# A change to a kernel

A Trainium2 kernel in raw Bass for eight cores. Each change is traced through the code before it is run; then its result is given, and at the end why.

## The inputs

From the reference program:

~~~python
kernel_name = 'mk_prb_d1_jaxref_1024_d9d627'
~~~

The reference program's inputs, by name, type and shape, before any split over the cores:

~~~text
L0_attn_x: float32 [16, 2048, 1024]
L0_attn_Wqkv: float32 [1024, 3072]
L0_attn_bqkv: float32 [3072]
L0_attn_Wproj: float32 [1024, 1024]
L0_attn_bproj: float32 [1024]
L0_attn_mapping: int32 [4096]
L0_ffn_w_gate: float32 [2816, 1024]
L0_ffn_w_up: float32 [2816, 1024]
L0_ffn_w_down: float32 [1024, 2816]
~~~

## The kernel

This version passes the check below. Parts that the changes do not touch are left out, as marked.

~~~python
import numpy as np
import ml_dtypes
import concourse.bass as bass
import concourse.mybir as mybir
from concourse.bass_utils import run_bass_kernel_spmd
from concourse.bass_core_rust import IndirectOffsetOnAxis
from contextlib import ExitStack
F32 = mybir.dt.float32
BF16 = mybir.dt.bfloat16
FP16 = mybir.dt.float16
I32 = mybir.dt.int32
U16 = mybir.dt.uint16
# ... lines 13 to 16 left out
SEQ = 2048
D = 1024
NT = SEQ // 128
NSEQ = 2
NTT = NSEQ * NT
# ... lines 22 to 24 left out
FI = 2816
NKC = D // 128
NIC = FI // 128
SCALE = 0.125
NSEG = 8
PB = [9, 9, 4]
OFFB = [0, 9, 18]
HU = 128 * PB[0]
NB = HU // 16
FD = 128 * OFFB[2]
# ... lines 35 to 50 left out
CHUNKS = []
# ... lines 52 to 57 left out
NCH = len(CHUNKS)
NWD = 3 * NKC
NPRO = 11
CHUNK_END = [min(NCH, NPRO + ((j + 1) * (NCH - NPRO) + 27) // (NTT - 4)) for j in range(NTT)]
LATE = [(k, r) for r in range(OFFB[2], NIC) for k in ("g", "u")] + [("d", r) for r in range(0, NKC, 2)]
NLATE = len(LATE)
LATE_AT = [2 + 3 * c for c in range(NLATE)]
NSHORT = 20
def unit_order():
    units, n, held = [], 0, list(range(NSHORT))
    for t in range(NTT):
        units += [(t, p, n, False) for p in range(2 if t < NSHORT else 3)]
        n += 1
        if t >= NSHORT:
# ... lines 72 to 76 left out
UNITS = unit_order()
NU = len(UNITS)
NG = UNITS[-1][2] + 1
FIRST_OF = [next(i for i, e in enumerate(UNITS) if e[0] == t) for t in range(NTT)]
LAST_OF = [max(i for i, e in enumerate(UNITS) if e[0] == t and not e[3]) for t in range(NTT)]
G_START = [next(i for i, e in enumerate(UNITS) if e[2] == n) for n in range(NG)]
G_LAST = [max(i for i, e in enumerate(UNITS) if e[2] == n) for n in range(NG)]
G_TILE = [UNITS[i][0] for i in G_LAST]
G_HELD = [UNITS[i][3] for i in G_LAST]
COL = [sum(len(UCH[e[1]]) for e in UNITS[:i]) for i in range(NU + 1)]
HELD_AT = [i for i, e in enumerate(UNITS) if e[3]]
LAG = 4
def slot_chunks(j):
    return list(range(CHUNK_END[j - 1] if j else NPRO, CHUNK_END[j]))
MORE = [("kt", 1, hp) for hp in range(HP)] + [("v", 1, kt, oc) for kt in range(4) for oc in range(2)]
# ... lines 92 to 103 left out
def fill_order():
    order = [("kt", 0, hp) for hp in range(HP)]
    order += [("q", 0, f) for f in range(4)]
    order += [("v", 0, kt, oc) for kt in range(4) for oc in range(2)]
    for j in range(NTT + 2):
        if j >= 2:
            order += [("p", j - 2, oc) for oc in range(2)]
        pair = j // 2 + 1
        if pair < NT:
# ... lines 113 to 122 left out
FILL = fill_order()
# ... lines 124 to 128 left out
    def inc(self, inst, n=1):
        inst.then_inc(self.h, n)
        self.v += n
        return self.v
def build_nc():
    nc = bass.Bass("TRN2", target_bir_lowering=False)
    xin = nc.dram_tensor("xin", [NSEQ * SEQ, D], F32, kind="ExternalInput").ap()
    Wqkv = nc.dram_tensor("Wqkv", [D, I3], F32, kind="ExternalInput").ap()
    Wproj = nc.dram_tensor("Wproj", [D, D], F32, kind="ExternalInput").ap()
    bvp = nc.dram_tensor("bvp", [2, D], F32, kind="ExternalInput").ap()
    bqk = nc.dram_tensor("bqk", [128, 2 * NKC], F32, kind="ExternalInput").ap()
    midx = nc.dram_tensor("midx", [128, 20], I32, kind="ExternalInput").ap()
    mseg = nc.dram_tensor("mseg", [1, 32], I32, kind="ExternalInput").ap()
    mrow = nc.dram_tensor("mrow", [2, D], I32, kind="ExternalInput").ap()
    wg = nc.dram_tensor("wg", [FI, D], F32, kind="ExternalInput").ap()
    wu = nc.dram_tensor("wu", [FI, D], F32, kind="ExternalInput").ap()
    wd = nc.dram_tensor("wd", [D, FI], F32, kind="ExternalInput").ap()
    ident_in = nc.dram_tensor("ident_in", [128, 128], BF16, kind="ExternalInput").ap()
    sel_in = nc.dram_tensor("sel_in", [128, 384], BF16, kind="ExternalInput").ap()
# ... lines 148 to 154 stand in the diff
    vd = [nc.dram_tensor(f"vd{s}", [(NSEG + 1) * 64, VW], BF16, kind="Internal").ap() for s in range(NSEQ)]
    BASE = 16512
    O_W0 = BASE
    O_W1 = O_W0 + 36864
    O_D = O_W1 + 36864
    O_L = O_D + 36864
    O_Q = O_L + 24576
    O_P = O_Q + 16384
    O_R = O_P + 16384
    O_END = 229344
    class Region:
        def __init__(self, start, end):
            self.at, self.end = start, end
        def place(self, name, shape, dt):
            n = 1
            for d in shape[1:]:
                n *= d
# ... lines 172 to 176 left out
    r0 = Region(O_W0, O_W1)
    wgT = [r0.place("wgT0", [128, NKC, HU], BF16)]
    wuT = [r0.place("wuT0", [128, NKC, HU], BF16)]
    r1 = Region(O_W1, O_D)
    wgT.append(r1.place("wgT1", [128, NKC, HU], BF16))
    wuT.append(r1.place("wuT1", [128, NKC, HU], BF16))
    wdT = Region(O_D, O_L).place("wdT", [128, OFFB[2], D], BF16)
# ... lines 184 to 210 left out
    po = [rl.place(f"po{i}", [128, D], F32) for i in range(2)]
# ... lines 212 to 226 left out
    rows = rr.place("rows", [128, D], BF16)
# ... lines 228 to 256 left out
    lrow = rq.place("lrow", [128, D], F32)
# ... lines 258 to 268 left out
    pp = [rb.place(f"pp{i}", [128, D], F32) for i in range(2)]
# ... lines 270 to 273 left out
    with ExitStack() as st:
        psb = lambda n, s, d: st.enter_context(nc.psum_tensor(n, s, d))
        mksem = lambda n: Sem(st.enter_context(nc.semaphore(n)))
# ... lines 277 to 282 left out
        psD = [acc[0][:], acc[1][:]]
# ... lines 284 to 286 left out
        ld_ix, ld_sg, ld_c, ld_mr = mksem("ld_ix"), mksem("ld_sg"), mksem("ld_c"), mksem("ld_mr")
        ld_row, ld_wk, ld_wv, ld_wq, ld_wp = [mksem("ld_" + n) for n in ("row", "wk", "wv", "wq", "wp")]
        ix_ok, sg_int, sg_ok, sg_ps, kv_ix = [mksem(n) for n in ("ix_ok", "sg_int", "sg_ok", "sg_ps", "kv_ix")]
        zero_ok, mk_f, mk_ok, vst_ok = [mksem(n) for n in ("zero_ok", "mk_f", "mk_ok", "vst_ok")]
        xk_ld = [mksem(f"xk_ld{i}") for i in range(NKT)]
        xq_ld = [mksem(f"xq_ld{i}") for i in range(4)]
        xg_ld = [mksem(f"xg_ld{i}") for i in range(2)]
        ln_bn, ln_ag, ln_e, ln_p, ln_rs, ln_ap = [mksem("ln_" + n) for n in ("bn", "ag", "e", "p", "rs", "ap")]
        turn_pe, turn_ev = mksem("turn_pe"), mksem("turn_ev")
        fill_pe, fill_ev = mksem("fill_pe"), mksem("fill_ev")
        kt_st = [mksem(f"kt_st{i}") for i in range(2)]
        v_st = [mksem(f"v_st{i}") for i in range(4)]
        z_st = mksem("z_st")
        p_st = [mksem(f"p_st{i}") for i in range(2)]
        k_ld = [mksem(f"k_ld{i}") for i in range(2)]
        v_ld = [mksem(f"v_ld{i}") for i in range(3)]
        s_pe, s_max, s_sub, s_exp = [mksem("s_" + n) for n in ("pe", "max", "sub", "exp")]
        pv_pe, pv_eps, pv_rcp, pv_ev = [mksem("pv_" + n) for n in ("pe", "eps", "rcp", "ev")]
        w_ld = [mksem(f"w_ld{i}") for i in range(3)]
        w_am, w_sc, w_rc, w_v, w_k, w_vh, w_rnd, w_out = [
            mksem("w_" + n) for n in ("am", "sc", "rc", "v", "k", "vh", "rnd", "out")]
# ... lines 308 to 316 stand in the diff
        xqh = [mksem(f"xqh{i}") for i in range(2)]
        l_ld, l_am, l_sc, l_rc, l_v, l_k, l_vh, l_rnd, l_out, l_tr = [
            mksem("l_" + n) for n in ("ld", "am", "sc", "rc", "v", "k", "vh", "rnd", "out", "tr")]
        gate_done, up_done, down_u = mksem("gate_done"), mksem("up_done"), mksem("down_u")
        silu_ev, copy_ev, h_k, h_vh = mksem("silu_ev"), mksem("copy_ev"), mksem("h_k"), mksem("h_vh")
        x_bn, x_ag, x_e, x_p, x_rs, x_n = [mksem("x_" + n) for n in ("bn", "ag", "e", "p", "rs", "n")]
        x_am, x_sc, x_rc, x_v, x_k, x_vh, x_rnd, x_out = [
# ... lines 324 to 334 stand in the diff
                return xgk[e[1] % 4]
            return xgk[4 + e[1]] if e[1] < 4 else xg[e[1] % 2]
        def value_store(seq, kt, oc):
            return 8 * seq + 2 * kt + oc
        v_stored = lambda seq: 16 * 2 * (seq + 1)
# ... lines 340 to 346 stand in the diff
                            z_st.inc(sync.dma_start(out=kd[seq][NSEG * 128:, :], in_=kzero[:]), 16)
                            for oc in range(2):
                                z_st.inc(sync.dma_start(out=vd[seq][NSEG * 64:, 520 * oc:520 * (oc + 1)],
                                                        in_=vst[0][0:64, :, :].rearrange("p h e -> p (h e)")), 16)
                    if c < NCH:
                        kind, r, c0, cw = CHUNKS[c]
                        src = {"d": wd, "g": wg, "u": wu}[kind]
                        if c >= 3:
                            sync.wait_ge(w_k.h, c - 2)
# ... lines 356 to 363 stand in the diff
                            w_tr[b % 2].inc(sync.dma_start(
                                out=wdq_dram[128 * r:128 * (r + 1), c0:c0 + cw],
                                in_=wc[b % 2][:, 0:cw].bitcast(BF16)), 16)
                        else:
                            dst = (wgT if kind == "g" else wuT)[r // PB[0]]
                            if b == NWD:
                                sync.wait_ge(ln_ap.h, NORM[("k", NKT - 1)] + 1)
                                sync.wait_ge(kt_st[0].h, 32)
                                sync.wait_ge(kt_st[1].h, 32)
                                sync.wait_ge(z_st.h, 96)
                            if b == NWD + 2 * PB[0]:
                                sync.wait_ge(fill_pe.h, FILL[("v", 1, 3, 1)] + 1)
                                for i in range(4):
                                    sync.wait_ge(v_st[i].h, v_stored(1))
                            w_tr[b % 2].inc(sync.dma_start_transpose(
                                out=dst[:, :, 128 * (r % PB[0]):128 * (r % PB[0] + 1)],
                                in_=wc[b % 2][:].bitcast(BF16)), 16)
                    if c in (NCH - 1, NCH + 1):
# ... lines 382 to 387 stand in the diff
                        sync.wait_ge(fill_pe.h, FILL[("q", NT - 2, 3)] + 1)
# ... lines 389 to 417 stand in the diff
                        sync.wait_ge(h_out.h, u + 1)
                        if u >= 4:
                            sync.wait_ge(down_u.h, u - 3)
                        hqt[u % 4].inc(sync.dma_start_transpose(
                            out=hqT[u % 4][:, 0:PB[p], :], in_=hc[u % 2][:, 0:128 * PB[p]].bitcast(BF16)), 16)
                    for t in range(2, NTT):
                        if s == FIRST_OF[t - 1]:
                            sync.wait_ge(x_out.h, t + 1)
                            sync.wait_ge(up_done.h, COL[LAST_OF[t - 2] + 1])
                            if t - 2 < NSHORT:
# ... lines 428 to 447 stand in the diff
                                sync.wait_ge(p_st[0].h, 16 * (NTT // 2))
                                sync.wait_ge(p_st[1].h, 16 * (NTT // 2))
                            sync.wait_ge(l_out.h, c + 1)
                            if kind == "d":
                                for i in range(2):
                                    l_tr.inc(sync.dma_start_transpose(
                                        out=wdL[:, :, 128 * (r + i):128 * (r + i + 1)],
                                        in_=lc[:, 512 * i:512 * (i + 1)].bitcast(BF16)), 16)
                            else:
                                l_tr.inc(sync.dma_start_transpose(
                                    out=(wgT if kind == "g" else wuT)[2][:, :, 128 * (r - OFFB[2]):128 * (r - OFFB[2] + 1)],
                                    in_=lc[:].bitcast(BF16)), 16)
                    for t in range(NSHORT):
                        if s == FIRST_OF[t] + 1:
# ... lines 462 to 477 stand in the diff
                            sync.wait_ge(xq_st[t % 2].h, 16 * (t // 2 + 1))
                            if i < 2:
                                sync.wait_ge(l_k.h, NLATE)
                            else:
# ... lines 482 to 489 stand in the diff
                    if e[0] == "k":
                        t = e[1]
                        col = 20 * (t // 4) + 16 + t % 4
                        if t >= 4:
                            pool.wait_ge(ln_ap.h, NORM[("k", t - 4)] + 1)
                        xk_ld[t].inc(pool.indirect_dma_start(
                            xgk[t % 4][:], None, xin[:, :], IndirectOffsetOnAxis(xidx[:, col:col + 1], 0)), 16)
                    else:
                        q = e[1]
                        col = 20 * (q // NT) + q % NT
                        if q >= 6:
                            pool.wait_ge(ln_ap.h, NORM[("q", q - 2)] + 1)
                        ld = xq_ld[q] if q < 4 else xg_ld[q % 2]
                        ld.inc(pool.indirect_dma_start(
                            raw_x(e)[:], None, xin[:, :], IndirectOffsetOnAxis(xidx[:, col:col + 1], 0)), 16)
                def gather_k(j):
                    seq, jj = j // NT, j % NT
# ... lines 507 to 512 left out
                def gather_v(j):
                    seq, jj = j // NT, j % NT
                    if j >= 3:
                        pool.wait_ge(pv_pe.h, j - 2)
# ... lines 517 to 519 left out
                def norm_scale(e):
# ... lines 521 to 525 left out
                    ln_e.inc(pool.tensor_scalar(o[:, 2:3], mv[:, 13:14], 1e-5, None, ALU.add))
# ... lines 527 to 530 left out
                def x_scale(t):
# ... lines 532 to 535 left out
                    x_e.inc(pool.tensor_scalar(o[:, 2:3], mv[:, 13:14], 1e-5, None, ALU.add))
# ... lines 537 to 590 left out
                for j in range(NTT):
                    if j + 1 < NTT:
                        if j + 1 == NT:
                            for i in range(2):
                                pool.wait_ge(kt_st[i].h, 32)
                            for i in range(4):
                                pool.wait_ge(v_st[i].h, v_stored(1))
                        pool.wait_ge(s_max.h, j + 1)
                        gather_k(j + 1)
                        if j >= 1:
                            pool.wait_ge(pv_pe.h, j)
                        gather_v(j + 1)
                    if j < 2:
                        for e in normed_in(j):
                            norm_scale(e)
                    if j + 7 < NTT:
                        gather_x(("q", j + 7))
                    if j >= 2:
                        for e in normed_in(j):
                            norm_scale(e)
                    if j == NTT - 4:
# ... lines 612 to 627 stand in the diff
                    n, t = TURN[e], NORM[e]
                    pe.wait_ge(ln_ap.h, t + 1)
                    if n >= 1:
                        pe.wait_ge(turn_ev.h, n)
                    m = None
                    for c in range(NKC):
                        m = pe.transpose(psT[:, 128 * c:128 * (c + 1)], xn[t % 2][:, 128 * c:128 * (c + 1)], ident[:])
                    assert turn_pe.v == n
                    turn_pe.inc(m)
                def turn_a(j):
                    n = TURN[("a", j)]
                    pe.wait_ge(pv_ev.h, j + 1)
                    pe.wait_ge(turn_ev.h, n)
                    m = None
                    for c in range(NKC):
                        m = pe.transpose(psT[:, 128 * c:128 * (c + 1)], atk[j % 2][:, 128 * c:128 * (c + 1)], ident[:])
                    assert turn_pe.v == n
                    turn_pe.inc(m)
                def bank(n):
                    if n >= 2:
                        pe.wait_ge(fill_ev.h, n - 1)
                    assert fill_pe.v == n, (fill_pe.v, n)
                    return acc[n % 2]
                def keys(seq, hp):
# ... lines 652 to 655 left out
                    a = bank(FILL[("kt", seq, hp)])
# ... lines 657 to 660 left out
                    fill_pe.inc(m)
                def values(seq, kt, oc):
                    if seq == 0 and kt == 0 and oc == 0:
# ... lines 664 to 666 left out
                    a = bank(FILL[("v", seq, kt, oc)])
                    pe.matmul(a[:], sel[:, 256:384], rows[:, 512 * oc:512 * (oc + 1)], start=True, stop=False)
                    m = None
                    for k in range(NKC):
                        m = pe.matmul(a[:], xnTk[seq][:, k, 128 * kt:128 * (kt + 1)],
                                      Wv_sb[:, k, 512 * oc:512 * (oc + 1)], start=False, stop=(k == NKC - 1))
                    fill_pe.inc(m)
                def queries(pair, f):
# ... lines 675 to 678 left out
                    a = bank(FILL[("q", pair, f)])
# ... lines 680 to 685 left out
                    fill_pe.inc(m)
                def scores(j):
                    b, pair = j % 2, j // 2
                    pe.wait_ge(k_ld[b].h, 32 * (j // 2 + 1))
                    pe.wait_ge(fill_ev.h, FILL[("q", pair, 3)] + 1)
# ... lines 691 to 696 left out
                    mask = rows[:, 64 * (j % NT):64 * (j % NT) + 64].rearrange("p q -> p () q").broadcast_to((128, HP, 64))
# ... lines 698 to 709 left out
                def weigh(j):
# ... lines 711 to 724 left out
                    pv_pe.inc(m)
                def project(j, oc):
                    if j == 0 and oc == 0:
                        pe.wait_ge(ld_wp.h, 16 * NKC)
                    if oc == 0:
                        pe.wait_ge(turn_ev.h, TURN[("a", j)] + 1)
                    a = bank(FILL[("p", j, oc)])
                    pe.matmul(a[:], sel[:, 128:256], rows[:, 512 * oc:512 * (oc + 1)], start=True, stop=False)
                    m = None
                    for c in range(NKC):
                        m = pe.matmul(a[:], atT[j % 2][:, c, :], Wp_sb[:, c, 512 * oc:512 * (oc + 1)],
                                      start=False, stop=(c == NKC - 1))
                    fill_pe.inc(m)
# ... lines 738 to 760 left out
                for j in range(NTT + 1):
# ... lines 762 to 771 left out
                    if pair < NT:
# ... lines 773 to 781 left out
                for s in range(NU + LAG):
                    if s < NU:
# ... lines 784 to 792 left out
                        if s == 0:
                            pe.wait_ge(w_tr[0].h, moved(NWD + 2 * PB[0] - 2))
                            pe.wait_ge(w_tr[1].h, moved(NWD + 2 * PB[0] - 1))
                        if s == 1:
                            pe.wait_ge(w_tr[0].h, moved(NCH - 2))
                            pe.wait_ge(w_tr[1].h, moved(NCH - 1))
                        if s == LAST_OF[NSHORT]:
# ... lines 800 to 809 left out
                            for k in range(NKC):
                                m = pe.matmul(psG[g % 3][:, 0:iw], xq[:, k, :], wgT[p][:, k, i0:i0 + iw],
                                              start=(k == 0), stop=(k == NKC - 1))
                            gate_done.inc(m)
                            if g >= 3:
                                pe.wait_ge(copy_ev.h, g - 2)
                            elif g == 0:
                                pe.wait_ge(pv_ev.h, NTT)
                            for k in range(NKC):
                                m = pe.matmul(psV[g % 3][:, 0:iw], xq[:, k, :], wuT[p][:, k, i0:i0 + iw],
                                              start=(k == 0), stop=(k == NKC - 1))
                            up_done.inc(m)
                            if g == 0:
                                project(NTT - 1, 0)
                                project(NTT - 1, 1)
                    u = s - LAG
                    if u >= 0:
# ... lines 827 to 833 stand in the diff
                        m = None
                        for oc in range(2):
                            for k in range(PB[p]):
                                wrows = wdL[:, k, 512 * oc:512 * (oc + 1)] if p == 2 else \
                                    wdT[:, OFFB[p] + k, 512 * oc:512 * (oc + 1)]
                                m = pe.matmul(psD[oc], hqT[u % 4][:, k, :], wrows,
                                              start=(u == G_START[n] and k == 0),
                                              stop=(u == G_LAST[n] and k == PB[p] - 1))
                        down_u.inc(m)
            @blk.scalar
            def _(act):
                def quant(c):
                    cw = CHUNKS[c][3]
                    act.wait_ge(w_v.h, c + 1)
                    w_k.inc(act.activation(wki[:, 0:cw], wrow[c % 3][:, 0:cw], AF.Copy, scale=QS14, bias=-0.5))
                    act.wait_ge(w_k.h, c + 1)
                    if c >= 2:
                        act.wait_ge(w_tr[c % 2].h, moved(c - 2))
# ... lines 852 to 860 left out
                def untwist_x(e):
                    n, t = TURN[e], e[1]
                    if e[0] == "k":
                        dst = xnTk[t // 4][:, :, 128 * (t % 4):128 * (t % 4 + 1)]
                    else:
                        dst = xnT[(t // 2) % 2][:, :, 128 * (t % 2):128 * (t % 2 + 1)]
                        if t >= 4:
                            act.wait_ge(fill_pe.h, FILL[("q", t // 2 - 2, 3)] + 1)
                    act.wait_ge(turn_pe.h, n + 1)
                    assert turn_ev.v == n
                    turn_ev.inc(act.copy(dst, psT[:].rearrange("p (c t) -> p c t", t=128)))
                def untwist_a(j):
                    n = TURN[("a", j)]
                    act.wait_ge(turn_pe.h, n + 1)
                    if j >= 2:
                        act.wait_ge(fill_pe.h, FILL[("p", j - 2, 1)] + 1)
                    assert turn_ev.v == n
                    turn_ev.inc(act.copy(atT[j % 2][:], psT[:].rearrange("p (c t) -> p c t", t=128)))
                def key_out(seq, hp):
                    n = FILL[("kt", seq, hp)]
                    act.wait_ge(fill_pe.h, n + 1)
# ... lines 882 to 892 left out
                def value_out(seq, kt, oc):
                    n, i = FILL[("v", seq, kt, oc)], value_store(seq, kt, oc)
                    act.wait_ge(fill_pe.h, n + 1)
# ... lines 896 to 898 left out
                    fill_ev.inc(act.copy(vst[i % 4][:, :, 0:64], h64(acc[n % 2][:])))
                    act.wait_ge(fill_ev.h, n + 1)
                    v_st[i % 4].inc(act.dma_start(
                        out=vd[seq][128 * kt:128 * (kt + 1), 520 * oc:520 * (oc + 1)],
                        in_=vst[i % 4][:].rearrange("p h e -> p (h e)")), 16)
                def query_out(pair, f):
                    n = FILL[("q", pair, f)]
                    act.wait_ge(fill_pe.h, n + 1)
                    if f == 0 and pair >= 2:
                        act.wait_ge(s_pe.h, 2 * (pair - 1))
                    assert fill_ev.v == n
                    act.activation(QT[pair % 2][:, 2 * f, :], acc[n % 2][:, 0:256], AF.Identity,
                                   bias=bq_sb[:, 2 * f:2 * f + 1], scale=1.0)
                    fill_ev.inc(act.activation(QT[pair % 2][:, 2 * f + 1, :], acc[n % 2][:, 256:512], AF.Identity,
                                               bias=bq_sb[:, 2 * f + 1:2 * f + 2], scale=1.0))
                def exponent(j):
                    act.wait_ge(s_sub.h, j + 1)
                    if j >= 2:
                        act.wait_ge(pv_pe.h, j - 1)
                    s_exp.inc(act.activation(sexp[j % 2][:], ssub[:], AF.Exp, scale=SCALE))
                def project_out(j):
                    for oc in range(2):
                        n = FILL[("p", j, oc)]
                        act.wait_ge(fill_pe.h, n + 1)
                        if j >= 2 and oc == 0:
                            act.wait_ge(p_st[j % 2].h, 16 * (j // 2))
# ... lines 925 to 931 stand in the diff
                                           bias=xr[t % 2][:, 1:2], scale=xr[t % 2][:, 0:1]))
                def x_cells(t):
                    act.wait_ge(x_v.h, t + 1)
                    x_k.inc(act.activation(xki[:], xb[t % 2][:], AF.Copy, scale=QS14, bias=-0.5))
                def x_centres(t):
                    act.wait_ge(x_k.h, t + 1)
                    if t >= 2:
                        act.wait_ge(xqt[t % 2].h, 16 * (t // 2))
                    x_vh.inc(act.activation(xc[t % 2][:].bitcast(FP16), xki[:], AF.Copy, scale=C_MUL, bias=C_ADD))
                ld_ix.inc(act.dma_start(out=mix[:], in_=midx[:, :]), 16)
                ld_sg.inc(act.dma_start(out=sgi[:], in_=mseg[:, :]), 16)
                ld_c.inc(act.dma_start(out=ident[:], in_=ident_in[:, :]), 16)
                ld_c.inc(act.dma_start(out=sel[:], in_=sel_in[:, :]), 16)
                ld_c.inc(act.dma_start(out=onesr[:], in_=ones_in[:, :]), 16)
                ld_c.inc(act.dma_start(out=iota[:], in_=iota_in[:, :]), 16)
                ld_mr.inc(act.dma_start(out=mri[:], in_=mrow[:, :]), 16)
                ld_c.inc(act.dma_start(out=bq_sb[:], in_=bqk[:, :]), 16)
# ... lines 949 to 998 left out
                for j in range(NTT + 1):
# ... lines 1000 to 1013 left out
                        quant(now[0])
                    pair = j // 2 + 1
                    if pair < NT:
                        query_out(pair, 2 * (j % 2))
                        query_out(pair, 2 * (j % 2) + 1)
                    for e in more_fills(j):
                        if e[0] == "kt":
                            key_out(e[1], e[2])
                        else:
                            value_out(e[1], e[2], e[3])
                    if j >= 1:
                        untwist_a(j - 1)
                    if j == NTT - 4:
                        x_norm(0)
                    if j == NTT - 2:
                        x_cells(0)
                        x_centres(0)
                        x_norm(1)
# ... lines 1032 to 1038 stand in the diff
                    hw = 128 * PB[UNITS[u][1]] if hq_now else 0
                    if hq_now:
                        act.wait_ge(h_v.h, u + 1)
                        h_k.inc(act.activation(hki[:, 0:hw], sg[u % 2][:, 0:hw], AF.Copy, scale=QS14, bias=-0.5))
                    for t in xt:
                        x_cells(t)
                    if hq_now:
                        act.wait_ge(h_k.h, u + 1)
                        if u >= 2:
                            act.wait_ge(hqt[(u - 2) % 4].h, 16 * ((u - 2) // 4 + 1))
                        elif u == 0:
                            act.wait_ge(w_tr[0].h, moved(NCH - 2))
                            act.wait_ge(w_tr[1].h, moved(NCH - 1))
                        h_vh.inc(act.activation(hc[u % 2][:, 0:hw].bitcast(FP16), hki[:, 0:hw], AF.Copy,
                                                scale=C_MUL, bias=C_ADD))
                    for t in xt:
                        x_centres(t)
                    for c in range(NLATE):
                        if s == LATE_AT[c] + 2:
                            act.wait_ge(l_v.h, c + 1)
                            l_k.inc(act.activation(lki[:], lrow[:], AF.Copy, scale=QS14, bias=-0.5))
                            act.wait_ge(l_k.h, c + 1)
# ... lines 1061 to 1066 stand in the diff
                            act.wait_ge(gate_done.h, g + 1)
                            silu_ev.inc(act.activation(sg[s % 2][:, i0:i0 + iw], psG[g % 3][:, 0:iw], AF.Silu))
                            act.wait_ge(up_done.h, g + 1)
                            if c == 0 and s >= 2:
                                act.wait_ge(h_mul.h, s - 1)
                            copy_ev.inc(act.copy(su[s % 2][:, i0:i0 + iw], psV[g % 3][:, 0:iw]))
                            if g == 0:
                                project_out(NTT - 1)
                    for t in range(2, NTT):
                        if s == FIRST_OF[t - 2]:
                            x_norm(t)
            @blk.vector
            def _(dve):
                def w_absmax(c):
                    cw = CHUNKS[c][3]
                    dve.wait_ge(w_ld[c % 3].h, 16 * (c // 3 + 1))
                    w_am.inc(dve.tensor_reduce(wam[:, 0:cw // 16], blocks(wrow[c % 3][:, 0:cw]), AX.X, ALU.max,
                                               apply_absolute_value=True))
# ... lines 1085 to 1098 left out
                def w_round(c):
                    b = wc[c % 2][:, 0:CHUNKS[c][3]]
                    dve.wait_ge(w_vh.h, c + 1)
                    w_rnd.inc(dve.tensor_scalar(b, b, GRID, GRID, ALU.add, ALU.subtract))
# ... lines 1103 to 1146 left out
                def weight_sum(j):
                    dve.wait_ge(pv_pe.h, j + 1)
# ... lines 1149 to 1181 left out
                def x_round(t):
                    b = xc[t % 2][:]
                    dve.wait_ge(x_vh.h, t + 1)
                    x_rnd.inc(dve.tensor_scalar(b, b, GRID, GRID, ALU.add, ALU.subtract))
# ... lines 1186 to 1190 left out
                def l_pre(c):
                    dve.wait_ge(l_ld.h, 16 * (c + 1))
                    l_am.inc(dve.tensor_reduce(lam[:], blocks(lrow[:]), AX.X, ALU.max, apply_absolute_value=True))
# ... lines 1194 to 1197 left out
                def l_divide(c):
                    dve.wait_ge(l_rc.h, c + 1)
                    l_v.inc(dve.tensor_tensor(blocks(lrow[:]), blocks(lrow[:]), spread(lrc[:], 64), ALU.mult))
                def l_post(c):
                    dve.wait_ge(l_vh.h, c + 1)
                    l_rnd.inc(dve.tensor_scalar(lc[:], lc[:], GRID, GRID, ALU.add, ALU.subtract))
# ... lines 1204 to 1207 left out
                ix_ok.inc(dve.tensor_scalar(xidx[:, 0:20], mix[:], 2047.0, 0.0, ALU.min, ALU.add))
                ix_ok.inc(dve.tensor_scalar(xidx[:, 20:40], mix[:], 2047.0, 2048.0, ALU.min, ALU.add))
# ... lines 1210 to 1222 left out
                mk_f.inc(dve.tensor_scalar(mrf[:], mri[:], -2047.0, 0.0, ALU.add, ALU.max))
# ... lines 1224 to 1229 left out
                kv_ix.inc(dve.tensor_scalar(kgi[:], psS[:, 0:32], 128.0, iota[:, 0:1], ALU.mult, ALU.add))
                sgp = psS[:, 0:32].rearrange("p (j h) -> p j h", h=2)
                kv_ix.inc(dve.tensor_scalar(vgi[0:64, :], sgp[0:64, :, 0], 64.0, iota[0:64, 1:2], ALU.mult, ALU.add))
                kv_ix.inc(dve.tensor_scalar(vgi[64:128, :], sgp[64:128, :, 1], 64.0, iota[64:128, 1:2],
                                            ALU.mult, ALU.add))
# ... lines 1235 to 1242 left out
                for j in range(NTT + 1):
# ... lines 1244 to 1276 left out
                    if j < NTT and now and now[-1] == NCH - 1:
                        left = True
                    elif left:
                        w_round(NCH - 1)
                        w_rescale(NCH - 1)
                        left = False
                    if j == NTT - 4:
                        x_stats(0)
                        x_aggr(0)
                    if j == NTT - 3:
                        x_pre(0)
                    if j == NTT - 2:
                        x_stats(1)
                        x_aggr(1)
                    if j == NTT - 1:
                        x_round(0)
                        x_rescale(0)
                        x_pre(1)
# ... lines 1295 to 1311 stand in the diff
                    u = s - 1
                    b = s - 2
                    pre = 0 <= u < NU
                    post = 0 <= b < NU
                    xt = [t for t in range(2, NTT) if s == FIRST_OF[t - 2]]
                    xr_ = [t for t in range(2, NTT) if s == FIRST_OF[t - 1]]
                    if pre:
                        nb = 8 * PB[UNITS[u][1]]
                        h = sg[u % 2][:, 0:16 * nb]
                        dve.wait_ge(silu_ev.h, COL[u + 1])
                        dve.wait_ge(copy_ev.h, COL[u + 1])
                        h_mul.inc(dve.tensor_mul(h, h, su[u % 2][:, 0:16 * nb]))
                    if post:
                        nw = 8 * PB[UNITS[b][1]]
                        w = hc[b % 2][:, 0:16 * nw]
                        dve.wait_ge(h_vh.h, b + 1)
                        h_rnd.inc(dve.tensor_scalar(w, w, GRID, GRID, ALU.add, ALU.subtract))
# ... lines 1329 to 1353 left out
                    for c in range(NLATE):
                        if s == LATE_AT[c]:
                            l_pre(c)
                        if s == LATE_AT[c] + 1:
                            l_divide(c)
                        if s == LATE_AT[c] + 2:
# ... lines 1360 to 1368 left out
def kernel(L0_attn_x, L0_attn_Wqkv, L0_attn_bqkv, L0_attn_Wproj, L0_attn_bproj,
           L0_attn_mapping, L0_ffn_w_gate, L0_ffn_w_up, L0_ffn_w_down):
    x = np.ascontiguousarray(np.asarray(L0_attn_x, dtype=np.float32).reshape(16 * SEQ, D))
    bqkv = np.asarray(L0_attn_bqkv, np.float32)
    bproj = np.asarray(L0_attn_bproj, np.float32)
    mapping = np.asarray(L0_attn_mapping, np.int32)[0:SEQ]
    p = np.arange(128)
    consts = dict(
# ... lines 1377 to 1383 left out
        wg=np.ascontiguousarray(np.asarray(L0_ffn_w_gate, np.float32)),
        wu=np.ascontiguousarray(np.asarray(L0_ffn_w_up, np.float32)),
        wd=np.ascontiguousarray(np.asarray(L0_ffn_w_down, np.float32)),
# ... lines 1387 to 1393 left out
    for c in range(8):
        m = dict(consts)
        m["xin"] = np.ascontiguousarray(x[c * NSEQ * SEQ:(c + 1) * NSEQ * SEQ, :])
# ... lines 1397 to 1399 left out
    return np.concatenate(outs, axis=0).reshape(16, SEQ, D)
~~~

## The check

Each version is built for the chip and then run in the instruction-level simulator with its race detector on. The run must end, and the outputs must be finite and agree with the reference within bounds. A version can fail by a data race, a semaphore race, a deadlock, NaN or inf, wrong values, a read of memory that it has not written, or a refusal by the build. The simulator fills memory that was never written with NaN and refuses most reads of bytes that still belong to an earlier tile.

## Change 1, to the kernel above

~~~diff
--- before.py
+++ after.py
@@ -148,7 +148,6 @@
     ones_in = nc.dram_tensor("ones_in", [1, 128], BF16, kind="ExternalInput").ap()
     iota_in = nc.dram_tensor("iota_in", [128, 2], F32, kind="ExternalInput").ap()
     out = nc.dram_tensor("out", [NSEQ * SEQ, D], F32, kind="ExternalOutput").ap()
-    partial_dram = nc.dram_tensor("partial_dram", [NSEQ * SEQ, D], F32, kind="Internal").ap()
     wdq_dram = nc.dram_tensor("wdq_dram", [D, FD], BF16, kind="Internal").ap()
     xq_dram = nc.dram_tensor("xq_dram", [NSHORT * 128, D], BF16, kind="Internal").ap()
     kd = [nc.dram_tensor(f"kd{s}", [(NSEG + 1) * 128, 512], BF16, kind="Internal").ap() for s in range(NSEQ)]
@@ -308,9 +307,8 @@
         w_tr = [mksem(f"w_tr{i}") for i in range(2)]
         wd_tr = mksem("wd_tr")
         xld = [mksem(f"xld{i}") for i in range(2)]
-        pld = [mksem(f"pld{i}") for i in range(2)]
-        padd = [mksem(f"padd{i}") for i in range(2)]
-        ost = [mksem(f"ost{i}") for i in range(2)]
+        x_add = [mksem(f"x_add{i}") for i in range(2)]
+        o_add = [mksem(f"o_add{i}") for i in range(2)]
         xqt = [mksem(f"xqt{i}") for i in range(2)]
         hqt = [mksem(f"hqt{i}") for i in range(4)]
         xq_st = [mksem(f"xq_st{i}") for i in range(2)]
@@ -324,11 +322,10 @@
             mksem("x_" + n) for n in ("am", "sc", "rc", "v", "k", "vh", "rnd", "out")]
         h_mul, h_am, h_sc, h_rc, h_v, h_rnd, h_out = [
             mksem("h_" + n) for n in ("mul", "am", "sc", "rc", "v", "rnd", "out")]
-        resid = mksem("resid")
+        down_ev = mksem("down_ev")
         late_trs = [0]
         for _k, _r in LATE:
             late_trs.append(late_trs[-1] + (2 if _k == "d" else 1))
-        add_count = [sum(1 for m in range(n + 1) if m % 2 == n % 2 and not G_HELD[m]) for n in range(NG)]
         moved = lambda c: 16 * (c // 2 + 1)
         def raw_x(e):
             if e[0] == "k":
@@ -340,7 +337,7 @@
         with nc.Block() as blk:
             @blk.sync
             def _(sync):
-                for c in range(NCH + 2):
+                for c in range(NCH + 3):
                     if c == 3:
                         sync.wait_ge(vst_ok.h, 1)
                         for seq in range(NSEQ):
@@ -356,8 +353,8 @@
                         w_ld[c % 3].inc(sync.dma_start(
                             out=wrow[c % 3][:, 0:cw],
                             in_=src[128 * r:128 * (r + 1), c0:c0 + cw]), 16)
-                    if c >= 2:
-                        b = c - 2
+                    if c >= 3:
+                        b = c - 3
                         kind, r, c0, cw = CHUNKS[b]
                         sync.wait_ge(w_out.h, b + 1)
                         if kind == "d":
@@ -382,6 +379,25 @@
                         t = (c - (NCH - 1)) // 2
                         sync.wait_ge(ln_ap.h, len(NORM))
                         xld[t].inc(sync.dma_start(out=xb[t][:], in_=xin[128 * t:128 * (t + 1), :]), 16)
+                def turn_wd(r0, r1):
+                    for r in range(r0, r1):
+                        wd_tr.inc(sync.dma_start_transpose(
+                            out=wdT[:, :, 128 * r:128 * (r + 1)],
+                            in_=wdq_dram[128 * r:128 * (r + 1), :]), 16)
+                def late_load(c):
+                    kind, r = LATE[c]
+                    if c == 0:
+                        sync.wait_ge(fill_pe.h, FILL[("q", NT - 1, 3)] + 1)
+                    else:
+                        sync.wait_ge(l_k.h, c)
+                    if kind == "d":
+                        l_ld.inc(sync.dma_start(
+                            out=lrow[:].rearrange("p (a c) -> p a c", a=2),
+                            in_=wd[128 * r:128 * (r + 2), FD:FI].rearrange("(a p) c -> p a c", p=128)), 16)
+                    else:
+                        l_ld.inc(sync.dma_start(
+                            out=lrow[:], in_=(wg if kind == "g" else wu)[128 * r:128 * (r + 1), :]), 16)
+                late_load(0)
                 for t in range(2):
                     sync.wait_ge(x_out.h, t + 1)
                     if t == 0:
@@ -389,29 +405,19 @@
                     xqt[t].inc(sync.dma_start_transpose(out=xqT[t][:], in_=xc[t][:].bitcast(BF16)), 16)
                     sync.wait_ge(x_k.h, t + 1)
                     xld[t].inc(sync.dma_start(out=xb[t][:], in_=xin[128 * (t + 2):128 * (t + 3), :]), 16)
-                sync.wait_ge(w_tr[0].h, moved(NWD - 2))
-                sync.wait_ge(w_tr[1].h, moved(NWD - 1))
-                sync.wait_ge(pv_pe.h, NTT)
-                for r in range(NKC):
-                    wd_tr.inc(sync.dma_start_transpose(
-                        out=wdT[:, :, 128 * r:128 * (r + 1)],
-                        in_=wdq_dram[128 * r:128 * (r + 1), :]), 16)
+                    if t == 0:
+                        sync.wait_ge(w_tr[0].h, moved(NWD - 2))
+                        sync.wait_ge(w_tr[1].h, moved(NWD - 1))
+                        sync.wait_ge(pv_pe.h, NTT)
+                        turn_wd(0, 2)
+                turn_wd(2, 5)
                 sync.wait_ge(w_tr[0].h, moved(NCH - 2))
                 sync.wait_ge(w_tr[1].h, moved(NCH - 1))
-                for r in range(2):
-                    sync.wait_ge(p_st[r].h, 16)
-                    pld[r].inc(sync.dma_start(out=pp[r][:], in_=partial_dram[128 * r:128 * (r + 1), :]), 16)
-                for s in range(0, NU + 7):
+                for s in range(0, NU + 2):
                     for t in range(4, NTT):
                         if s == FIRST_OF[t - 3] + 1:
                             sync.wait_ge(x_k.h, t - 1)
                             xld[t % 2].inc(sync.dma_start(out=xb[t % 2][:], in_=xin[128 * t:128 * (t + 1), :]), 16)
-                    for n in range(NG):
-                        if s == G_LAST[n] + LAG + 1:
-                            t = G_TILE[n]
-                            dst = partial_dram if t < NSHORT and not G_HELD[n] else out
-                            sync.wait_ge(resid.h, 2 * (n + 1))
-                            ost[n % 2].inc(sync.dma_start(out=dst[128 * t:128 * (t + 1), :], in_=pp[n % 2][:]), 16)
                     u = s - 2
                     if 0 <= u < NU:
                         p = UNITS[u][1]
@@ -428,20 +434,12 @@
                                 sync.wait_ge(xq_st[t % 2].h, 16 * (t // 2))
                             xqt[t % 2].inc(sync.dma_start_transpose(out=xqT[t % 2][:],
                                                                     in_=xc[t % 2][:].bitcast(BF16)), 16)
+                    if s == 2:
+                        turn_wd(5, NKC)
                     for c in range(NLATE):
                         kind, r = LATE[c]
-                        if s == LATE_AT[c] - 1:
-                            if c == 0:
-                                sync.wait_ge(fill_pe.h, FILL[("q", NT - 1, 3)] + 1)
-                            else:
-                                sync.wait_ge(l_k.h, c)
-                            if kind == "d":
-                                l_ld.inc(sync.dma_start(
-                                    out=lrow[:].rearrange("p (a c) -> p a c", a=2),
-                                    in_=wd[128 * r:128 * (r + 2), FD:FI].rearrange("(a p) c -> p a c", p=128)), 16)
-                            else:
-                                l_ld.inc(sync.dma_start(
-                                    out=lrow[:], in_=(wg if kind == "g" else wu)[128 * r:128 * (r + 1), :]), 16)
+                        if c >= 1 and s == LATE_AT[c] - 1:
+                            late_load(c)
                         if s == LATE_AT[c] + 3:
                             if c == 0:
                                 sync.wait_ge(fill_ev.h, len(FILL))
@@ -462,16 +460,6 @@
                             sync.wait_ge(xqt[t % 2].h, 16 * (t // 2 + 1))
                             xq_st[t % 2].inc(sync.dma_start(out=xq_dram[128 * t:128 * (t + 1), :],
                                                             in_=xqT[t % 2][:].rearrange("p k c -> p (k c)")), 16)
-                    for n in range(2, NG):
-                        if s == G_LAST[n - 2] + LAG + 2:
-                            t = G_TILE[n]
-                            sync.wait_ge(ost[n % 2].h, 16 * (n // 2))
-                            if G_HELD[n]:
-                                sync.wait_ge(ost[t % 2].h, 16 * (t // 2 + 1))
-                            else:
-                                sync.wait_ge(p_st[t % 2].h, 16 * (t // 2 + 1))
-                            pld[n % 2].inc(sync.dma_start(out=pp[n % 2][:],
-                                                          in_=partial_dram[128 * t:128 * (t + 1), :]), 16)
                     for i, u in enumerate(HELD_AT):
                         if s == u - 2:
                             t = UNITS[u][0]
@@ -482,8 +470,8 @@
                                 sync.wait_ge(up_done.h, COL[HELD_AT[i - 2] + 1])
                             xqh[i % 2].inc(sync.dma_start(out=xqH[i % 2][:].rearrange("p k c -> p (k c)"),
                                                           in_=xq_dram[128 * t:128 * (t + 1), :]), 16)
-                sync.wait_ge(ost[0].h, 16 * ((NG + 1) // 2))
-                sync.wait_ge(ost[1].h, 16 * (NG // 2))
+                sync.wait_ge(o_add[0].h, 16 * ((NG + 1) // 2))
+                sync.wait_ge(o_add[1].h, 16 * (NG // 2))
             @blk.gpsimd
             def _(pool):
                 def gather_x(e):
@@ -612,16 +600,25 @@
                         x_scale(0)
                     if j == NTT - 2:
                         x_scale(1)
-                for s in range(0, NU + 2):
+                for s in range(0, NU + LAG + 3):
+                    for n in range(NG):
+                        if s == G_LAST[n] + LAG + 2:
+                            t = G_TILE[n]
+                            pool.wait_ge(down_ev.h, 2 * (n + 1))
+                            pool.wait_ge(x_add[t % 2].h, 16 * (t // 2 + 1))
+                            if G_HELD[n]:
+                                pool.wait_ge(o_add[t % 2].h, 16 * (t // 2 + 1))
+                            o_add[n % 2].inc(pool.dma_start(out=out[128 * t:128 * (t + 1), :], in_=pp[n % 2][:],
+                                                            accum_op=ALU.add), 16)
                     for t in range(2, NTT):
                         if s == FIRST_OF[t - 2]:
                             x_scale(t)
-                    for n in range(NG):
-                        if s == G_LAST[n] + 1 and not G_HELD[n]:
-                            t = G_TILE[n]
-                            pool.wait_ge(pld[n % 2].h, 16 * (n // 2 + 1))
-                            padd[n % 2].inc(pool.dma_start(out=pp[n % 2][:], in_=xin[128 * t:128 * (t + 1), :],
-                                                           accum_op=ALU.add), 16)
+                    for t in range(NTT):
+                        if s == FIRST_OF[t] + 2:
+                            pool.wait_ge(p_st[t % 2].h, 16 * (t // 2 + 1))
+                            x_add[t % 2].inc(pool.dma_start(out=out[128 * t:128 * (t + 1), :],
+                                                            in_=xin[128 * t:128 * (t + 1), :],
+                                                            accum_op=ALU.add), 16)
             @blk.tensor
             def _(pe):
                 def turn_x(e):
@@ -827,7 +824,7 @@
                         t, p, n, held = UNITS[u]
                         pe.wait_ge(hqt[u % 4].h, 16 * (u // 4 + 1))
                         if u == G_START[n] and n >= 1:
-                            pe.wait_ge(resid.h, 2 * n)
+                            pe.wait_ge(down_ev.h, 2 * n)
                         if u == 0:
                             pe.wait_ge(wd_tr.h, 16 * NKC)
                             pe.wait_ge(fill_ev.h, len(FILL))
@@ -925,7 +922,7 @@
                         assert fill_ev.v == n
                         fill_ev.inc(act.copy(po[j % 2][:, 512 * oc:512 * (oc + 1)], acc[n % 2][:]))
                     act.wait_ge(fill_ev.h, FILL[("p", j, 1)] + 1)
-                    p_st[j % 2].inc(act.dma_start(out=partial_dram[128 * j:128 * (j + 1), :], in_=po[j % 2][:]), 16)
+                    p_st[j % 2].inc(act.dma_start(out=out[128 * j:128 * (j + 1), :], in_=po[j % 2][:]), 16)
                 def x_norm(t):
                     act.wait_ge(x_rs.h, t + 1)
                     x_n.inc(act.activation(xb[t % 2][:], xb[t % 2][:], AF.Identity,
@@ -1032,7 +1029,7 @@
                     if j == NTT:
                         x_cells(1)
                         x_centres(1)
-                for s in range(0, NU + 2):
+                for s in range(0, NU + LAG + 2):
                     u = s - 2
                     xt = [t for t in range(2, NTT) if s == FIRST_OF[t - 1]]
                     hq_now = 0 <= u < NU
@@ -1061,6 +1058,13 @@
                             if c >= 1:
                                 act.wait_ge(l_tr.h, 16 * late_trs[c])
                             l_vh.inc(act.activation(lc[:].bitcast(FP16), lki[:], AF.Copy, scale=C_MUL, bias=C_ADD))
+                    for n in range(NG):
+                        if s == G_LAST[n] + LAG + 1:
+                            act.wait_ge(down_u.h, G_LAST[n] + 1)
+                            if n >= 2:
+                                act.wait_ge(o_add[n % 2].h, 16 * (n // 2))
+                            for oc in range(2):
+                                down_ev.inc(act.copy(pp[n % 2][:, 512 * oc:512 * (oc + 1)], psD[oc]))
                     if s < NU:
                         for c, (i0, iw) in enumerate(UCH[UNITS[s][1]]):
                             g = COL[s] + c
@@ -1295,17 +1299,7 @@
                     if j == NTT:
                         x_round(1)
                         x_rescale(1)
-                for s in range(0, NU + LAG + 1):
-                    for n in range(NG):
-                        if s == G_LAST[n] + LAG + 1:
-                            dve.wait_ge(down_u.h, G_LAST[n] + 1)
-                            if G_HELD[n]:
-                                dve.wait_ge(pld[n % 2].h, 16 * (n // 2 + 1))
-                            else:
-                                dve.wait_ge(padd[n % 2].h, 16 * add_count[n])
-                            for oc in range(2):
-                                resid.inc(dve.tensor_add(pp[n % 2][:, 512 * oc:512 * (oc + 1)], psD[oc],
-                                                         pp[n % 2][:, 512 * oc:512 * (oc + 1)]))
+                for s in range(0, NU + 2):
                     for t in range(2, NTT):
                         if s == FIRST_OF[t - 2] + 1:
                             x_pre(t)
~~~

### Trace

1. Hunks in order.
- `partial_dram` goes; projections now land in `out`.
- `pld`, `padd`, `ost` go; `x_add[2]` and `o_add[2]` come. `resid` becomes `down_ev`; `add_count` goes.
- Sync's weight loop runs to `NCH + 3` and handles transpose `b = c - 3`.
- Sync gains `turn_wd` and `late_load`. `late_load(0)` moves ahead of the unit loop, and the `wdT` transposes split into 0-2, 2-5 and 5-8.
- Sync loses the `pp` loads and final stores, and its loop ends at `NU + 2`. Its closing wait is on `o_add`.
- Pool runs to `NU + LAG + 3`. It adds `xin` into `out` (`x_add`) and `pp` into `out` (`o_add`).
- PE waits `down_ev` instead of `resid`. Act's `p_st` stores go to `out`.
- Act runs to `NU + LAG + 2` and copies `psD` into `pp`. Vector drops its residual add and ends at `NU + 2`.

2. Weight loop. Does delaying the transpose lock the pipeline? Load c waits `w_k.h, c - 2`, the first quantising step of chunk c-3. That step needs only transposes older than the ones now delayed, and transpose c-3 waits for the same chunk's `w_out` anyway. At c = 27 the load needs chunk 24's first step, then b = 24 = NWD meets its region waits; chunk 26 is held behind it as it was before. The last trip, c = NCH+2, moves b = NCH-1, so no transpose is lost.

3. One place tightens. At c = NCH-1 sync waits `ln_ap.h, len(NORM)` with transposes issued only through NCH-4. `quant(NCH-1)` waits `moved(NCH-3)`, issued on the next trip. With NCH = 60 (24 + 36 chunks), `CHUNK_END[26]` is 11 + 1350//28 = 59 and `CHUNK_END[27]` is 60, so chunk 59 belongs to `slot_chunks(27)`. The last query gather is q = 31 at j = 24, and pair 15 is consumed from j = 28, so its norm falls in slot 27 or earlier. Act's exact order there is in the left-out lines (1000 to 1013). No printed line shows the norm behind that quant, so this stays an open minor risk.

4. `late_load(0)` writes `lrow`. It still waits for `FILL[("q", NT - 1, 3)] + 1`, the last query matmul. The region's other tenants are in left-out lines; the same named wait guards the write, and nothing printed contradicts it.

5. `turn_wd`. The first call follows `w_tr` for both parities and `pv_pe.h, NTT`, so the source DRAM is written and the region's attention readers are finished. Calls (2,5) and (5,8) follow on the same engine's program. The third comes at s = 2, after `h_out >= 1` and `x_out >= 3`. Neither needs PE's step s = 4, where PE waits `wd_tr.h, 16 * NKC` = 128. All eight add 16 and only the total is awaited, so that wait is unambiguous. No cycle appears.

6. `psD` evacuation. For n = 0, `G_LAST[0]` = 1, so Act at s = 6 waits `down_u >= 2`, met by PE at s = 5. PE at s = 6 starts unit u = 2 and waits `down_ev >= 2`. Act places the copies before its own s = 6 gate work, so nothing circles. ScalarE may read PSUM and write SBUF, and both halves of `pp` are fresh writes. At the end, u = NU-1 gives Act s = NU+4, below NU+6, and Pool s = NU+5, below NU+7.

7. Reuse of `pp` and the `o_add` count. Act for n >= 2 waits `o_add[n % 2].h, 16 * (n // 2)` before rewriting `pp[n % 2]`. Pool issues the add for n only after `down_ev >= 2*(n+1)`, hence after add n-2 landed. One `o_add` DMA per semaphore is in flight at a time, and the counts are exact. The accumulating DMA is issued from GpSimd, the only queue the Trainium skill's DMA page allows for accumulation.

8. Base write of `out`. `project_out(j)` waits `p_st[j % 2]` >= 16*(j//2) before reusing `po`, so consecutive stores on one `p_st` semaphore are also separated. Pool's `p_st[t % 2].h, 16 * (t // 2 + 1)` before the `xin` add therefore does mean tile t has landed.

9. `x_add`: does the same hold? The increments come from
`if s == FIRST_OF[t] + 2:` ... `x_add[t % 2].inc(pool.dma_start(... accum_op=ALU.add), 16)`.
Short tiles have two units, so `FIRST_OF` is 0, 2, 4, 6. Tile 0 is issued at s = 2, tile 1 at s = 4, tile 2 at s = 6. Tiles 0 and 2 share `x_add[0]`.

10. What separates tile 0's completion from tile 2's issue? Tile 2's only new wait is `p_st[0].h, 32`, about Act's projection stores. The `x_scale` calls in between concern tile statistics; their left-out lines predate `x_add`. The first wait on `x_add[0]` is in the `o_add` block at s = `G_LAST[0] + LAG + 2` = 7, one step after tile 2 was issued. So two DMAs of +16 each are outstanding on one semaphore when the wait for 16 stands.

11. Can that wait be met by different increments? Each DMA posts +1 from up to 16 engines, and the Trainium skill's DMA page warns that with two in flight on one semaphore the lower threshold can pass on the later one's partial completions. It also says two DMAs through one queue are not ordered in completing. So `x_add[0] >= 16` does not prove that tile 0's `xin` add has landed. The pattern repeats: n = 1 waits at s = 9, after tile 3's issue at s = 8.

12. Consequence. Pool then issues `o_add` for tile 0, an accumulate onto the same rows of `out` that `x_add` may still be reading and writing. The same page says such a write in between is lost. The memory hazard therefore hangs on the ambiguous count, which is the primary fault.

13. Held groups wait `o_add[t % 2]` >= 16*(t//2+1). Group t < 20 has n = t, its adds are serialised per parity as in step 7, and that wait closes cleanly. The final sync waits cover all NG adds.

14. Weighing. Evacuation, `pp` reuse and DRAM bases are closed by printed waits. The slot-27 ordering is a small unseen deadlock risk. The `x_add` wait is ambiguous from the first tile on every schedule, because the second DMA always precedes the first wait in Pool's program and nothing orders the first DMA's completion before it. The forecast is a semaphore race reported on `x_add`, with the data race on `out` as its follower.

Verdict before the run: it fails with a semaphore race (chance of passing: 14 in 100).

### Result

The version was refused by the build.

~~~text
AssertionError: dma_start(accum_op=add): each DMA descriptor would accumulate 8192 source elements, over the DGE compute engine's limit of 2048 (NEURON_ISA_TPB_DMA_MAX_CCE_ELEMENT); on TRN2 such a descriptor aborts, hangs or returns wrong sums. Pass max_dma_last_dim=8192 (bytes) or smaller to split the rows.
  line 1386, in kernel: nc = build_nc()
  line 475, in build_nc: @blk.gpsimd
  line 619, in _: x_add[t % 2].inc(pool.dma_start(out=out[128 * t:128 * (t + 1), :],
~~~

## Trying a fix

The message stops at the `x_add` DMA: each descriptor would accumulate 8192 source elements against a limit of 2048. Both `out[128 * t:128 * (t + 1), :]` and `xin[128 * t:128 * (t + 1), :]` are contiguous DRAM blocks of 128 * 1024 = 131072 fp32 elements. Spread as 16 runs, that gives 8192 each. The removed `padd` add wrote `pp`, whose SBUF partitions kept runs at 1024; `o_add` reads `pp` and stays there too. The change made the add DRAM to DRAM. The repair must cap each run: 4096 bytes is one row, 1024 elements. The same statement carries the slip of steps 10 and 11: tiles t and t + 2 are in flight on one `x_add`. Waiting for the earlier count before issuing closes that while keeping the direct add.

~~~diff
--- before.py
+++ after.py
@@ -617,7 +617,9 @@
                         if s == FIRST_OF[t] + 2:
                             pool.wait_ge(p_st[t % 2].h, 16 * (t // 2 + 1))
+                            if t >= 2:
+                                pool.wait_ge(x_add[t % 2].h, 16 * (t // 2))
                             x_add[t % 2].inc(pool.dma_start(out=out[128 * t:128 * (t + 1), :],
                                                             in_=xin[128 * t:128 * (t + 1), :],
-                                                            accum_op=ALU.add), 16)
+                                                            accum_op=ALU.add, max_dma_last_dim=4096), 16)
             @blk.tensor
             def _(pe):
~~~

Runs of 1024 elements fit the limit of 2048, and 128 of them still divide over 16 engines. Pool's new wait names only its own earlier adds, so it closes no cycle, and every later `x_add` increment now follows the counted ones. The `o_add` of a tile then follows its landed `xin` add. What remains is the slot-27 order from step 3 and region tenants in left-out lines, which the build refusal may have hidden. Chance of passing: 76 in 100.

The patched version passed the check.

The run confirms that the descriptor cap gets past the build and that the patched version passes; it was not run on a chip. The added `x_add` wait ran only together with the cap, so its need is not proven by a run, though the code calls for it. The patch cures the fault. It gives up the overlap of the `xin` adds of tiles t and t + 2. The printed code shows no further place to mend; the slot-27 order and the region tenants rest on left-out lines, and for them only the passing run speaks.

## Why change 1 failed

The deciding rule is the message's limit on what one descriptor may accumulate, which the Trainium skill's DMA page also gives as the maximum for trn2. One descriptor moves one contiguous run. Before the change, the accumulating `padd` DMA ended in an SBUF tile, whose partition rows broke the transfer into short runs. With DRAM on both sides no partition row broke the contiguous block of 131072 elements; the 8192 of the message is a sixteenth of it. `o_add` still reads an SBUF tile and keeps that protection.

On a chip. The build refuses this version, so no program exists and nothing reaches a chip.

The trace in hindsight. Steps 9 to 12 are the place. They quote the `x_add` DMA and examine only its semaphore, taking it that an accumulating DMA from GpSimd is legal whatever its size. Step 7 checked the queue for `o_add`, but no step checked the descriptor length of either accumulate. Step 12 is therefore wrong to call the ambiguous count the primary fault, and step 14's forecast of a reported semaphore race did not come true. The shapes were printed: `xin` and `out` are `[NSEQ * SEQ, D]` F32, and both operands are DRAM.

The race that step 14 ranked first stands in the printed code, but it was not run, since a build refusal comes before any race can be reported. An increment that a wait does not count is safe when it is ordered after the wait or after the increments that the wait counted; tile 2's was ordered after neither. The patched version does not have this fault: its added `x_add` wait is met before tile 2 is issued.

To carry over. For any accumulating DMA, count the elements that one descriptor would accumulate, which is the contiguous run left after every split, and compare that with the 2048-element limit that the DMA page gives for trn2. Count again when a change takes away an SBUF side, because its partition rows no longer break the run.
